# A change to a kernel

A Trainium2 kernel in raw Bass. Each change is traced through the code before it is run; then its result is given, and at the end why.

## The inputs

From the reference program:

~~~python
kernel_name = 'mk_xattn_ffn_d2_seqx_r8_9a0997'
~~~

The reference program's inputs, by name, type and shape:

~~~text
x: float32 [8, 256, 128]
ctx_1024: float32 [8, 256, 128]
L0_xattn_wq: float32 [128, 128]
L0_xattn_bq: float32 [128]
L0_xattn_wk: float32 [128, 128]
L0_xattn_bk: float32 [128]
L0_xattn_wv: float32 [128, 128]
L0_xattn_bv: float32 [128]
L0_xattn_wo: float32 [128, 128]
L0_xattn_bo: float32 [128]
L0_ffn_w1: float32 [512, 128]
L0_ffn_conv_w: float32 [512, 1, 3]
L0_ffn_conv_b: float32 [512]
L0_ffn_w2: float32 [128, 512]
L1_xattn_Wq: float32 [128, 1024]
L1_xattn_bq: float32 [1024]
L1_xattn_Wk: float32 [128, 1024]
L1_xattn_bk: float32 [1024]
L1_xattn_Wv: float32 [128, 1024]
L1_xattn_bv: float32 [1024]
L1_xattn_Wo: float32 [1024, 128]
L1_xattn_bo: float32 [128]
L1_ffn_gate_kernel: float32 [128, 16]
L1_ffn_gate_bias: float32 [16]
L1_ffn_w_gate: float32 [16, 128, 64]
L1_ffn_w_up: float32 [16, 128, 64]
L1_ffn_w_down: float32 [16, 64, 128]
L1_ffn_sw_gate: float32 [128, 128]
L1_ffn_sw_up: float32 [128, 128]
L1_ffn_sw_down: float32 [128, 128]
~~~

## The kernel

This version passes the check below. Parts that the changes do not touch are left out, as marked.

~~~python
from contextlib import ExitStack
import numpy as np
import concourse.bass as bass
from concourse import mybir
F32 = mybir.dt.float32
BF16 = mybir.dt.bfloat16
ALU = mybir.AluOpType
ACT = mybir.ActivationFunctionType
AX = mybir.AxisListType
P = 128
B, S = 8, 256
T = S // P
H0, D0 = 16, 8
WIN = 64
NB = S // WIN
KEYS = 2 * WIN
QT = 32
KT = WIN + QT
HG = 4
PARTS = 3
COMBOS = [(0, 0), (0, 1), (1, 0), (0, 2), (2, 0), (1, 1)]
ROWS = len(COMBOS) * D0
# ... lines 23 to 28 stand in the diff
RING = 3
AHEAD = 5
TOPK, GROUPS, TOPG, GSCALE = 4, 4, 2, 2.5
EG = E // GROUPS
LN_EPS, Q_EPS = 1e-5, 1e-5
# ... lines 34 to 38 left out
SCALE1 = float(D1) ** -0.5
INPUTS = ["x", "ctx", "ctxT", "w0", "columns", "bo", "w1", "w2", "Wq", "Wk", "Wv", "Wo", "bo1",
          "gk", "gb", "mg", "mu", "md"]
COUNT = {"x_in": 16, "ctxT_in": 16, "ctx_in": 16, "qk_rows": 16 * 2 * len(COMBOS), "max_rows": 32, "out_st": 16,
         "xres": 1, "xnT_ps": 1, "xnT_sb": 1, "qk_ps": 1, "qk_sb": 4, "split_r": 1, "split_mid": 1, "parts": 1,
         "v_ps": 1, "v_sb": 1, "s_ps": 8, "rowmax": 8, "maxT_ps": 1, "max_hi": 1, "max_lo": 1,
         "st_ps": 8, "probs": 8, "pv_ps": NB, "rden": 2, "o_div": 2, "op_ps": 1, "x1": 1, "x1_kept": 1,
         "q1_max": 1, "q1_clip": 1, "q1_rec": 1, "q1_s": 1, "q1_inv": 1, "q1_big": 2, "q1_int": 1, "q1T_ps": 1, "q1b_ps": 1,
# ... lines 47 to 53 stand in the diff
for _p in ("l1", "l2", "l3", "l4"):
    COUNT.update({_p + "_st": T, _p + "_mv": T, _p + "_ve": 1, _p + "_rs": 1, _p + "_xn": T})
def layers_kernel(nc, a, out):
    ctx = ExitStack()
    with ctx:
        def sb(name, shape, dt=F32):
            return ctx.enter_context(nc.sbuf_tensor(name, shape, dt))
        def ps(name, shape, dt=F32):
            return ctx.enter_context(nc.psum_tensor(name, shape, dt))
        sem = {n: ctx.enter_context(nc.semaphore(n)) for n in COUNT}
        loaded = {n: ctx.enter_context(nc.semaphore("ld_" + n)) for n in ("l0", "queries", "keys", "ffn", "l1", "sums", "moe")}
        s_fill = ctx.enter_context(nc.semaphore("s_fill"))
        s_const = ctx.enter_context(nc.semaphore("s_const"))
        s_setv = ctx.enter_context(nc.semaphore("s_setv"))
        s_setp = ctx.enter_context(nc.semaphore("s_setp"))
# ... lines 69 to 75 stand in the diff
                if b >= 0:
                    eng.wait_ge(sem[name], b * n + (n if k is None else k + 1))
            else:
                eng.wait_ge(sem[name], b * n + (n if k is None else k + 1))
        w0 = sb("w0_s", [P, 4, P])
        wq, wk, wv, wo = (w0[:, i, :] for i in range(4))
        columns = sb("columns_s", [P, 3 + 4 * HC + 3 * C1])
# ... lines 83 to 87 left out
        bo, bo1 = sb("bo_s", [P, P]), sb("bo1_s", [P, P])
        w1, w2 = sb("w1_s", [P, HC * P]), sb("w2_s", [P, HC * P])
        w1q, w2q = sb("w1q", [P, HC * P], BF16), sb("w2q", [P, HC * P], BF16)
# ... lines 91 to 102 stand in the diff
        mask_s = sb("mask_s", [P, T, KT], BF16)
        mask_t = sb("mask_t", [P, 2, WIN], BF16)
        denom = sb("denom", [P, HG, HG * D0])
        pick = sb("pick", [96, EC, 2, M1], BF16)
        mhalf, eps = sb("mhalf", [P, T]), sb("eps", [P, T])
# ... lines 108 to 110 left out
        ctxT = sb("ctxT_s", [P, WIN + S])
        ctx_all = sb("ctx_all", [P, B, S])
        xn = {p: sb(p + "_xn_s", [P, T, P]) for p in ("l1", "l2", "l3", "l4")}
# ... lines 114 to 117 left out
        xnT = sb("xnT", [P, S])
        qk = sb("qk", [P, 2, S])
        rem = sb("rem", [P, 2, S])
        parts = sb("parts_s", [P, PARTS, 2, S], BF16)
        Q = sb("Q", [ROWS + 2, H0, S], BF16)
        K = sb("K", [ROWS + 2, H0, WIN + S], BF16)
        V = sb("V", [P, NB, H0 // HG, HG, HG * D0])
# ... lines 125 to 129 left out
        x1, x1k = sb("x1_s", [P, T, P]), sb("x1k_s", [P, T, P])
# ... lines 131 to 140 left out
        int2 = sb("int2", [P, HC, S], BF16)
        x2 = sb("x2_s", [P, T, P])
        x2res = sb("x2res_s", [P, T, P])
# ... lines 144 to 150 stand in the diff
        x4T = sb("x4T", [P, S])
        lth = sb("lth", [P, T, E])
# ... lines 153 to 160 left out
        cparts = sb("cparts", [P, T, PARTS, 32], BF16)
# ... lines 162 to 167 left out
        A = [ps(f"A{i}", [P, 512]) for i in range(2)]
        O = ps("O", [P, 2, S])
        F = [ps(f"F{i}", [P, 512]) for i in range(2)]
        MB = [ps(f"M{i}", [P, 512]) for i in range(3)]
        R = [MB[0], MB[1], F[0]]
        CB = [MB[2][:, :], O[:, :, :].rearrange("p a s -> p (a s)")]
        Y = F[1]
# ... lines 175 to 180 stand in the diff
        MOE_LOADS = [(gk, "gk"), (mg, "mg"), (mu, "mu"), (md, "md")]
        N_L0 = 16 * 3
        N_FFN = 16 * len(FFN_LOADS)
# ... lines 184 to 191 stand in the diff
                eng.dma_start(t_[tuple([slice(None)] * len(t_.shape))], a[n]).then_inc(loaded[group], 16)
        def wait_made(eng, sem_, steps, name):
            eng.wait_ge(sem_, len(steps) - steps[::-1].index(name))
# ... lines 195 to 203 stand in the diff
                have(sp, "xres", b - 1)
                have(sp, "l1_xn", b - 1)
                sp.dma_start(x_s[:, :, :], a["x"][b].rearrange("(t p) d -> p t d", p=P)).then_inc(sem["x_in"], 16)
            def load_ctxT(b):
                have(sp, "v_ps", b - 1)
                sp.dma_start(ctxT[:, WIN:], a["ctxT"][b]).then_inc(sem["ctxT_in"], 16)
            def load_ctx(b):
                have(sp, "g_ps", b - 1)
                sp.dma_start(ctxn[:, :, :], a["ctx"][b].rearrange("(t p) d -> p t d", p=P)).then_inc(sem["ctx_in"], 16)
            def spread_parts(b):
# ... lines 214 to 228 stand in the diff
                    sp.dma_start(Q[ROWS + part:ROWS + part + 1, :, :], nhl[:, part, :]).then_inc(sem["max_rows"], 16)
            def store(b):
# ... lines 231 to 246 stand in the diff
                if nxt2:
                    load_x(t + 2)
                    load_ctxT(t + 2)
                if nxt:
                    load_ctx(t + 1)
                if nxt:
# ... lines 253 to 272 stand in the diff
                iteration(t)
            iteration(B - 2, nxt2=False)
            iteration(B - 1, nxt=False, nxt2=False)
# ... lines 276 to 278 left out
        def _(pool):
            done = [0]
            def step(ins):
                assert done[0] < len(CONSTS)
                done[0] += 1
                ins.then_inc(s_const, 1)
                pool.wait_ge(s_const, done[0])
            def make_idents():
                for m_, name in ((ident, "ident"), (identb, "identb")):
                    wait_made(pool, s_fill, FILLS, name)
                    step(pool.affine_select(out=m_[:, :], in_=m_[:, :], compare_op=ALU.not_equal, fill=1.0, base=0,
                                            pattern=[[-1, P]], channel_multiplier=1))
            def make_masks():
                wait_made(pool, s_fill, FILLS, "mask_s")
# ... lines 293 to 309 left out
            def make_pick():
                wait_made(pool, s_fill, FILLS, "pick")
                for k in range(PARTS):
                    m_ = pick[32 * k:32 * k + 32, :, :, :]
                    step(pool.affine_select(out=m_, in_=m_, compare_op=ALU.is_equal, fill=0.0, base=0,
                                            pattern=[[-2, EC], [-1, 2], [0, M1]], channel_multiplier=1))
                assert done[0] == len(CONSTS), done[0]
            def norm(p, b):
                have(pool, p + "_mv", b)
                pool.tensor_tensor(lve[p][:, :], lmv[p][:, :, 1], eps[:, :], ALU.add).then_inc(sem[p + "_ve"], 1)
                have(pool, p + "_ve", b)
                have(pool, p + "_xn", b - 1)
                pool.tensor_tensor(lrs[p][:, :], lve[p][:, :], mhalf[:, :], ALU.pow).then_inc(sem[p + "_rs"], 1)
            def residual(b):
                have(pool, "x_in", b)
                have(pool, "x1", b - 1)
                pool.tensor_tensor(xres[:, :, :], x_s[:, :, :], bo[:, None, :].broadcast_to([P, T, P]), ALU.add)\
                    .then_inc(sem["xres"], 1)
            def split_rem(b):
                have(pool, "qk_sb", b)
                pool.tensor_tensor(rem[:, :, :], qk[:, :, :], parts[:, 0, :, :], ALU.subtract).then_inc(sem["split_r"], 1)
            def split_low(b):
                have(pool, "split_mid", b)
                pool.tensor_tensor(parts[:, 2, :, :], rem[:, :, :], parts[:, 1, :, :], ALU.subtract)\
                    .then_inc(sem["parts"], 1)
# ... lines 335 to 345 left out
            def iteration(t, stage1=True, stage2=True, nxt=True, nxt2=True):
# ... lines 347 to 355 left out
                if nxt:
                    residual(t + 1)
                if stage2:
# ... lines 359 to 374 stand in the diff
                iteration(t)
            iteration(B - 2, nxt2=False)
            iteration(B - 1, nxt=False, nxt2=False)
            iteration(B, stage1=False, nxt=False, nxt2=False)
        @block.scalar
        def _(act):
            def front(b):
# ... lines 382 to 387 stand in the diff
                for high in (True, False):
                    for i, (bias, scale) in enumerate(((bqs[:, :], SCALE0), (bk, 1.0))):
                        nc.scalar.activation(parts[:, 0, i, :] if high else qk[:, i, :],
                                             proj_bank(b)[:, S * i:S * i + S],
                                             ACT.Identity, bias=bias, scale=scale).then_inc(sem["qk_sb"], 1)
            def split_mid(b):
                have(act, "split_r", b)
                nc.scalar.activation(parts[:, 1, :, :], rem[:, :, :], ACT.Copy).then_inc(sem["split_mid"], 1)
            def spread_mid(b, i):
                have(act, "split_mid", b)
                have(act, "st_ps", b - 1)
                c = len(COMBOS) - 1
                dst = Q[D0 * c:D0 * c + D0, :, :] if i == 0 else K[D0 * c:D0 * c + D0, :, WIN:]
                act.dma_start(dst, parts[:, 1, i, :]).then_inc(sem["qk_rows"], 16)
            def exps(b, first, last):
                for k in range(first, last):
                    n = k // 2
                    have(act, "st_ps", b, k)
                    have(act, "pv_ps", b, n - 2) if n >= 2 else have(act, "pv_ps", b - 1, n + 2)
                    nc.scalar.activation(PT[:, n % 2, 8 * (k % 2):8 * (k % 2) + 8, :].rearrange("p h q -> p (h q)"),
                                         A[k % 2][:, :], ACT.Exp).then_inc(sem["probs"], 1)
# ... lines 409 to 435 left out
            def gram(b):
                have(act, "g_ps", b)
                have(act, "p_ps", b - 1)
                nc.scalar.activation(G[:, :], F[0][:, 0:P], ACT.Copy).then_inc(sem["g_sb"], 1)
            def gram_values(b, k):
                have(act, "p_ps", b, k)
                have(act, "m_ps", b - 1)
                nc.scalar.activation(PG[:, 4 * k:4 * k + 4, :].rearrange("p h j -> p (h j)"), F[1 - k % 2][:, :],
                                     ACT.Copy).then_inc(sem["p_sb"], 1)
# ... lines 445 to 452 left out
            def logits(b):
                have(act, "lg_ps", b)
                have(act, "gate", b - 1)
                nc.scalar.activation(lth[:, :, :].rearrange("p t e -> p (t e)"), MB[1][:, 0:T * E], ACT.Tanh,
                                     scale=0.5).then_inc(sem["lg_th"], 1)
# ... lines 458 to 467 left out
            def moe(b):
# ... lines 469 to 472 left out
                nc.scalar.activation(cT[:, :], MB[2][0:96, 0:P].bitcast(BF16), ACT.Copy).then_inc(sem["cT_sb"], 1)
                weights(b, 0)
                weights(b, 1)
                for c in range(AHEAD, MC):
# ... lines 477 to 494 stand in the diff
                if nxt:
                    front(t + 1)
# ... lines 497 to 534 left out
                    experts(t - 1, 1)
                if stage2:
# ... lines 537 to 550 stand in the diff
            iteration(B - 1, nxt=False)
            iteration(B, stage1=False, nxt=False)
        @block.tensor
        def _(pe):
            def front(b):
                have(pe, "l1_xn", b)
                have(pe, "q1b_sb", b - 2)
                for t in range(T):
                    last = pe.transpose(proj_bank(b)[:, P * t:P * t + P], xn["l1"][:, t, :], ident[:, :])
                last.then_inc(sem["xnT_ps"], 1)
            def values_proj(b):
                have(pe, "ctxT_in", b)
                have(pe, "probs", b - 1)
                for n in range(NB):
# ... lines 565 to 567 left out
            def qk_proj(b):
                have(pe, "xnT_sb", b)
                bank = proj_bank(b)
                pe.matmul(bank[:, 0:S], wq, xnT[:, :], start=True, stop=True)
                pe.matmul(bank[:, S:2 * S], wk, ctxT[:, WIN:], start=True, stop=True).then_inc(sem["qk_ps"], 1)
            def row_scores(b, first, last):
                if first == 0:
                    have(pe, "qk_rows", b)
                for k in range(first, last):
                    t, hg = k // 4, k % 4
                    bank = A[(k + 1) % 2]
# ... lines 579 to 594 left out
            def max_rows(b):
                have(pe, "rowmax", b)
                pe.transpose(A[1][0:H0 * T, 0:P], mx[:, :, :].rearrange("p h t -> p (h t)"), ident[:, :])\
                    .then_inc(sem["maxT_ps"], 1)
# ... lines 599 to 613 left out
                last.then_inc(sem["st_ps"], 1)
# ... lines 615 to 632 left out
            def out_proj(b):
                have(pe, "o_div", b)
                for t in range(T):
                    last = pe.matmul(O[:, 0, P * t:P * t + P], oT[:, P * t:P * t + P], wo, start=True, stop=True)
                last.then_inc(sem["op_ps"], 1)
# ... lines 638 to 681 left out
            def gram(b):
# ... lines 683 to 687 left out
                last.then_inc(sem["g_ps"], 1)
            def gram_values(b, k):
# ... lines 690 to 694 left out
                pe.matmul(F[1 - k % 2][:, :], G[:, :], BV[:, 4 * k:4 * k + 4, :], start=True, stop=True)\
                    .then_inc(sem["p_ps"], 1)
            def mix(b, first, last):
                if first == 0:
                    have(pe, "p_sb", b)
                    have(pe, "m_b", b - 1)
# ... lines 701 to 709 stand in the diff
                have(pe, "qk_sb", b + 2) if not isinstance(b, int) or b < B - 2 else None
                for t in range(T):
# ... lines 712 to 730 left out
            def gate_up(b, c):
# ... lines 732 to 737 left out
                bank = R[c % RING]
# ... lines 739 to 803 left out
            def setup_bo():
                pe.matmul(O[:, 0, 0:P], bv.broadcast_to([P, P]), wo, start=True, stop=True).then_inc(s_bias, 1)
            def setup_products(first, last):
                pe.wait_ge(loaded["keys"], 16) if first == 0 else pe.wait_ge(loaded["l1"], N_L1)
# ... lines 808 to 814 stand in the diff
                        c = 4 * (k % 2) + i
                        for odd in range(2):
                            p0 = D1 * odd
                            last = pe.matmul(pair[odd][:, P * i:P * i + P], lhs[p0:p0 + D1, c, :], rhs[p0:p0 + D1, c, :],
                                             start=True, stop=True, skip_group_check=True)
                    last.then_inc(s_setp, 1)
# ... lines 821 to 845 stand in the diff
                    mix(t - 1, 0, 2)
# ... lines 847 to 854 stand in the diff
                if stage1:
                    for k in range(2):
# ... lines 857 to 876 left out
                if stage1:
                    values(t, 2)
                    values(t, 3, 0, 1)
                if stage2:
# ... lines 881 to 888 stand in the diff
                    turn3(t - 1)
                if nxt:
# ... lines 891 to 902 left out
                if stage2:
                    logits(t - 1)
                    gate_up(t - 1, 0)
# ... lines 906 to 931 stand in the diff
            iteration(B - 1, nxt=False)
            iteration(B, stage1=False, nxt=False)
        @block.vector
        def _(dve):
            v = nc.vector
            setv = [0]
            def step(ins):
                setv[0] += 1
                ins.then_inc(s_setv, 1)
            def norm_stats(p, src, b, after=None):
                for t in range(T):
                    if after:
                        have(dve, after, b, t)
                    v.bn_stats(lst[p][:, t, :], src[:, t, :]).then_inc(sem[p + "_st"], 1)
# ... lines 946 to 948 left out
            def norm_apply(p, src, b):
                have(dve, p + "_rs", b)
                for t in range(T):
                    v.tensor_scalar(xn[p][:, t, :], src[:, t, :], lmv[p][:, t, 0:1], lrs[p][:, t:t + 1],
                                    ALU.subtract, ALU.mult).then_inc(sem[p + "_xn"], 1)
            def front(b):
                have(dve, "x_in", b)
                norm_stats("l1", x_s, b)
            def front_apply(b):
                have(dve, "xnT_ps", b - 1)
                norm_apply("l1", x_s, b)
            def values_in(b):
                have(dve, "v_ps", b)
                have(dve, "pv_ps", b - 1)
                src = A[0][:, :].rearrange("p (w h d) -> p w h d", h=HG, d=D0)
                dst = V[:, :, :, :, :].rearrange("p n g h c -> p (n g) (h c)")
# ... lines 965 to 989 left out
            def add1(b):
                have(dve, "op_ps", b)
                have(dve, "xres", b)
                have(dve, "x1_kept", b - 1)
                v.tensor_tensor(x1[:, :, :], O[:, 0, :].rearrange("p (t d) -> p t d", t=T), xres[:, :, :], ALU.add)\
                    .then_inc(sem["x1"], 1)
            def ffn_norm(b):
                have(dve, "x1", b)
                norm_stats("l2", x1, b)
            def ffn_max(b):
                have(dve, "l2_xn", b)
                v.tensor_reduce(am1[:, :], xn["l2"][:, :, :], AX.X, ALU.max, apply_absolute_value=True)\
                    .then_inc(sem["q1_max"], 1)
# ... lines 1003 to 1014 left out
                    v.tensor_scalar(big1[:, t, :], xn["l2"][:, t, :], s1[:, t:t + 1], MAGIC, ALU.mult, ALU.add)\
# ... lines 1016 to 1041 left out
            def ffn_quant2(b):
# ... lines 1043 to 1054 left out
                v.tensor_scalar(s2[:, :], rc2[:, :], 127.0, None, ALU.mult).then_inc(sem["q2_s"], 1)
# ... lines 1056 to 1067 left out
            def add2(b):
                have(dve, "f_ps", b)
                have(dve, "q2_inv", b)
                have(dve, "x1_kept", b)
                have(dve, "x2res", b - 1)
# ... lines 1073 to 1081 stand in the diff
                v.tensor_copy(M[:, :], MB[0][:, 0:P]).then_inc(sem["m_sb"], 1)
            def norm3(b):
                norm_stats("l3", x2, b, "x2")
            def attend(b):
                have(dve, "a_ps", b)
                have(dve, "x2res", b)
                for t in range(T):
                    v.tensor_tensor(x3[:, t, :], MB[2][:, P * t:P * t + P], x2res[:, t, :], ALU.add).then_inc(sem["x3"], 1)
                norm_stats("l4", x3, b, "x3")
            def route(b, rows, quant):
# ... lines 1092 to 1124 left out
                for t in range(T):
                    ins = v.tensor_tensor(emask[:, t, 0:E].rearrange("p (g e) -> p g e", g=GROUPS),
# ... lines 1127 to 1155 left out
            def gate(b, c):
# ... lines 1157 to 1159 left out
                v.scalar_tensor_tensor(out=ga[:, c % RING, :], in0=gth[:, c % RING, :], scalar=1.0,
                                       in1=R[c % RING][:, 0:S], op0=ALU.add, op1=ALU.mult).then_inc(sem["m_a"], 1)
            def gate_by_up(b, c):
# ... lines 1163 to 1166 left out
                else:
                    v.scalar_tensor_tensor(out=inter[:, c, :], in0=ga[:, c % RING, :], scalar=0.5,
                                           in1=R[c % RING][:, S:2 * S], op0=ALU.mult, op1=ALU.mult).then_inc(sem["m_b"], 1)
# ... lines 1170 to 1175 left out
            def put(name, ap, value):
                made.append(name)
                v.memset(ap, value).then_inc(s_fill, 1)
            def fill_first():
                put("mhalf", mhalf[:, :], -0.5)
                put("eps", eps[:, :], LN_EPS)
# ... lines 1182 to 1201 stand in the diff
                v.tensor_tensor(bo[:, :], bo[:, :], O[:, 0, 0:P], ALU.add).then_inc(s_bias, 1)
            def setup_queries():
                dve.wait_ge(loaded["queries"], 16)
                step(v.tensor_reduce(qsum[:, :], Wq[:, :, :], AX.X, ALU.add))
                dve.wait_ge(s_setv, 1)
                step(v.tensor_tensor(qshift[:, :], bq1, qsum[:, :], ALU.subtract))
                dve.wait_ge(s_setv, 2)
                step(v.tensor_scalar(qsum[:, :], qshift[:, :], 1.0 / P, None, ALU.mult))
                dve.wait_ge(s_setv, 3)
# ... lines 1211 to 1213 left out
            def setup_magnitudes():
                dve.wait_ge(loaded["ffn"], N_FFN)
                for i, w_ in enumerate((w1, w2)):
# ... lines 1217 to 1224 stand in the diff
                dve.wait_ge(s_setv, setv[0])
            def setup_weights():
                for i, w_ in enumerate((w1, w2)):
                    step(v.tensor_scalar(w_[:, :], w_[:, :], wrec[:, i:i + 1], MAGIC, ALU.mult, ALU.add))
                dve.wait_ge(s_setv, setv[0])
                for w_ in (w1, w2):
                    step(v.tensor_scalar(w_[:, :], w_[:, :], MAGIC, 1.0, ALU.subtract, ALU.min))
                dve.wait_ge(s_setv, setv[0])
                for w_, q_ in ((w1, w1q), (w2, w2q)):
                    step(v.tensor_scalar(q_[:, :], w_[:, :], -1.0, None, ALU.max))
                step(v.memset(hs[:, :, 0:1], 0.0))
# ... lines 1236 to 1283 stand in the diff
                if stage1:
                    attn_out(t, 0)
# ... lines 1286 to 1304 left out
                if stage2:
# ... lines 1306 to 1312 left out
                    for c in range(AHEAD, MC):
                        gate(t - 1, c)
                        if nxt:
                            row_max(t + 1, c - 1)
# ... lines 1317 to 1352 stand in the diff
            iteration(B - 2, nxt2=False)
            iteration(B - 1, nxt=False, nxt2=False)
# ... lines 1355 to 1392 left out
~~~

## The check

Each version is built for the chip and then run in the instruction-level simulator with its race detector on. The run must end, and the outputs must be finite and agree with the reference within bounds. A version can fail by a data race, a semaphore race, a deadlock, NaN or inf, wrong values, a read of memory that it has not written, or a refusal by the build. The simulator fills memory that was never written with NaN and refuses most reads of bytes that still belong to an earlier tile.

## Change 1, to the kernel above

~~~diff
--- before.py
+++ after.py
@@ -23,6 +23,7 @@
 HC = 4
 H1, D1 = 16, 64
 C1 = H1 * D1 // P
+BSTEP = P + 2 * B
 E, M1 = 16, 64
 EC = E * M1 // P
 MC = EC + 1
@@ -47,7 +48,7 @@
          "q1T_sb": 1, "q1b_sb": 1, "h_ps": 2, "h_sb": 2, "c_mid": HC, "c_left": HC, "c_all": HC, "th": 2, "silu": 2,
          "hT_ps": 2, "q2_max": 2, "q2_clip": 1, "q2_rec": 1, "q2_s": 1, "q2_inv": 1, "q2b_ps": 1, "q2b_sb": 1,
          "q2_big": T, "q2_int": T, "f_ps": T, "x2": T, "x2res": 1,
-         "g_ps": 1, "g_sb": 1, "p_ps": 4, "p_sb": 4, "u_slot": 1, "m_ps": 1, "m_sb": 1,
+         "g_ps": 1, "g_sb": 1, "p_ps": 4, "p_sb": 4, "m_ps": 1, "m_sb": 1,
          "x3T_ps": 1, "x3T_sb": 1, "a_ps": 1, "x3": T, "x4T_ps": 1, "x4T_sb": 1,
          "lg_ps": 1, "lg_th": 1, "gate": 21, "cT_ps": 1, "cT_sb": 1,
          "gu_ps": MC, "cb_ps": EC // 2, "cb_sb": EC // 2, "g_th": MC, "m_a": MC, "m_b": MC, "m_c": EC, "y_ps": 1, "out_sb": 1}
@@ -69,7 +70,8 @@
         s_seta = ctx.enter_context(nc.semaphore("s_seta"))
         s_gate2 = ctx.enter_context(nc.semaphore("s_gate2"))
         s_bias = ctx.enter_context(nc.semaphore("s_bias"))
-        s_rows = ctx.enter_context(nc.semaphore("s_rows"))
+        s_fix = ctx.enter_context(nc.semaphore("s_fix"))
+        s_fixr = ctx.enter_context(nc.semaphore("s_fixr"))
         def have(eng, name, b, k=None):
             n = COUNT[name]
             if isinstance(b, int):
@@ -91,12 +93,13 @@
         wabs, wmean, wrec = sb("wabs", [P, 2]), sb("wmean", [P, 2]), sb("wrec", [P, 2])
         Wq, Wk, Wv, Wo = (sb(n, [P, C1, P]) for n in ("Wq_s", "Wk_s", "Wv_s", "Wo_s"))
         qsum, qshift = sb("qsum", [P, C1]), sb("qshift", [P, C1])
-        bkd, bvd = sb("bkd", [P, C1, H1]), sb("bvd", [P, C1, H1])
+        bkd, bvd = sb("bkd", [P, C1 * BSTEP]), sb("bvd", [P, C1 * BSTEP])
         AT, BV = sb("AT", [P, H1, P]), sb("BV", [P, H1, P])
-        csum = sb("csum", [P, B])
-        uflat, pflat = sb("uflat", [B, H1 * P]), sb("pflat", [B, H1 * P])
-        urow, prow = sb("urow", [H1, B, P]), sb("prow", [H1, B, P])
-        arow, brow, brow_n = sb("arow", [H1, P]), sb("brow", [H1, P]), sb("brow_n", [H1, P])
+        csum = sb("csum", [P, (2 * H1 - 1) * B])
+        own = sb("own", [P, B])
+        usum, psum, psum_b = sb("usum", [P, P]), sb("psum", [P, P]), sb("psum_b", [P, P])
+        arow, brow, brow_n = sb("arow", [P, P]), sb("brow", [P, P]), sb("brow_n", [P, P])
+        bown, pown = sb("bown", [P, B, P]), sb("pown", [P, B, P])
         gk, gb, gbh = sb("gk_s", [P, E]), sb("gb_s", [P, E]), sb("gbh", [P, E])
         mg, mu, md = (sb(n, [P, MC, P]) for n in ("mg_s", "mu_s", "md_s"))
         ident, identb, ones = sb("ident", [P, P]), sb("identb", [P, P], BF16), sb("ones", [P, P])
@@ -144,7 +147,6 @@
         ctxn = sb("ctxn", [P, T, P])
         G = sb("G", [P, P])
         PG = sb("PG", [P, H1, P])
-        uslot = sb("uslot", [H1, P])
         M = sb("M", [P, P])
         x3T = sb("x3T", [P, S])
         x3 = sb("x3_s", [P, T, P])
@@ -175,6 +177,8 @@
         OV = [O[:, 0, :], MB[2][:, 0:S]]
         def proj_bank(b):
             return A[1] if isinstance(b, int) and b == 0 else MB[1]
+        def product_banks(k):
+            return (MB[0], MB[2]) if k % 2 == 0 else F
         block = ctx.enter_context(nc.Block())
         FFN_LOADS = [(w1, "w1"), (w2, "w2")]
         L1_LOADS = [(Wv, "Wv"), (Wo, "Wo")]
@@ -184,8 +188,8 @@
         N_L1 = 16 * len(L1_LOADS)
         N_SUMS = 16 * 2
         N_MOE = 16 * (len(MOE_LOADS) + 1)
-        FILLS = ["mhalf", "eps", "pad", "ident", "identb", "K_empty", "mask_s", "mask_t", "K", "V", "denom", "ones",
-                 "pick", "cparts"] + ["denom_own"] * HG
+        FILLS = ["mhalf", "eps", "pad", "ident", "identb", "mask_s", "mask_t", "K", "K_empty", "denom", "ones",
+                 "cparts"] + ["denom_own"] * HG + ["V", "pick"]
         CONSTS = ["ident", "identb"] + ["mask_s"] * 10 + ["mask_t"] * 3 + ["pick"] * PARTS
         def load(eng, group, tensors):
             for t_, n in tensors:
@@ -195,9 +199,8 @@
         SV_WQ = 3 + C1
         SV_ABS = SV_WQ + 2
         SV_SCALES = SV_ABS + 2
-        SV_BD = SV_SCALES + 12 + 7
-        SV_ROWS = SV_BD + 3
-        SV_END = SV_ROWS + 9
+        SV_BD = SV_SCALES + 12 + 9
+        SA_AT, SA_BV = 1 + 4, 1 + 8
         @block.sync
         def _(sp):
             def load_x(b):
@@ -214,15 +217,18 @@
                 have(sp, "st_ps", b - 1)
                 for part, made in enumerate(("qk_sb", "split_mid", "parts")):
                     have(sp, made, b, 0)
-                    for c, (pq, _) in enumerate(COMBOS[:-1]):
-                        if pq == part:
-                            sp.dma_start(Q[D0 * c:D0 * c + D0, :, :], parts[:, pq, 0, :]).then_inc(sem["qk_rows"], 16)
+                    queries(b, part)
                     if part == 0:
                         have(sp, "qk_sb", b, 1)
-                    for c, (_, pk) in enumerate(COMBOS[:-1]):
-                        if pk == part:
-                            sp.dma_start(K[D0 * c:D0 * c + D0, :, WIN:], parts[:, pk, 1, :])\
-                                .then_inc(sem["qk_rows"], 16)
+                    keys(b, part)
+            def queries(b, part):
+                for c, (pq, _) in enumerate(COMBOS[:-1]):
+                    if pq == part:
+                        sp.dma_start(Q[D0 * c:D0 * c + D0, :, :], parts[:, pq, 0, :]).then_inc(sem["qk_rows"], 16)
+            def keys(b, part):
+                for c, (_, pk) in enumerate(COMBOS[:-1]):
+                    if pk == part:
+                        sp.dma_start(K[D0 * c:D0 * c + D0, :, WIN:], parts[:, pk, 1, :]).then_inc(sem["qk_rows"], 16)
             def spread_max(b):
                 have(sp, "max_lo", b)
                 for part in range(2):
@@ -231,16 +237,12 @@
                 have(sp, "out_sb", b)
                 sp.dma_start(out[b].rearrange("(t p) d -> p t d", p=P), y[:, :, :]).then_inc(sem["out_st"], 16)
             load_x(0)
-            load(sp, "l0", [(w0, "w0"), (columns, "columns")])
-            sp.dma_start(bo[:, :], a["bo"].partition_broadcast(P)).then_inc(loaded["l0"], 16)
+            load(sp, "l0", [(w0, "w0")])
             wait_made(sp, s_fill, FILLS, "pad")
             load_ctxT(0)
+            load(sp, "l0", [(columns, "columns")])
+            sp.dma_start(bo[:, :], a["bo"].partition_broadcast(P)).then_inc(loaded["l0"], 16)
             wait_made(sp, s_fill, FILLS, "K")
-            def regroup():
-                sp.wait_ge(s_setv, SV_ROWS + 8)
-                for src, dst in ((uflat, urow), (pflat, prow)):
-                    for b_ in range(B):
-                        sp.dma_start(dst[:, b_, :], src[b_:b_ + 1, :]).then_inc(s_rows, 16)
             def iteration(t, nxt=True, nxt2=True, stage2=True):
                 if nxt:
                     spread_parts(t + 1)
@@ -253,20 +255,34 @@
                     spread_max(t + 1)
                 if stage2:
                     store(t - 1)
-            spread_parts(0)
+            have(sp, "qk_sb", 0, 0)
+            queries(0, 0)
+            load_ctxT(1)
+            have(sp, "split_mid", 0)
+            queries(0, 1)
+            keys(0, 1)
+            load_x(1)
+            have(sp, "parts", 0)
+            queries(0, 2)
+            keys(0, 2)
+            load_ctx(0)
             sp.dma_start(bo1[:, :], a["bo1"].partition_broadcast(P)).then_inc(loaded["sums"], 16)
             sp.dma_start(ctx_all[:, :, :], a["ctxT"].rearrange("b p s -> p b s")).then_inc(loaded["sums"], 16)
-            load_x(1)
-            load_ctxT(1)
-            load_ctx(0)
             spread_max(0)
-            spread_parts(1)
+            load(sp, "moe", MOE_LOADS)
+            sp.dma_start(gb[:, :], a["gb"].partition_broadcast(P)).then_inc(loaded["moe"], 16)
+            have(sp, "st_ps", 0)
+            have(sp, "qk_sb", 1, 0)
+            queries(1, 0)
+            have(sp, "split_mid", 1)
+            queries(1, 1)
+            keys(1, 1)
+            have(sp, "parts", 1)
+            queries(1, 2)
+            keys(1, 2)
             load_x(2)
             load_ctxT(2)
             load_ctx(1)
-            load(sp, "moe", MOE_LOADS)
-            sp.dma_start(gb[:, :], a["gb"].partition_broadcast(P)).then_inc(loaded["moe"], 16)
-            regroup()
             spread_max(1)
             iteration(1)
             with sp.Fori(2, B - 2) as t:
@@ -359,16 +375,30 @@
                     weigh(t - 1)
                 if nxt2:
                     norm("l1", t + 2)
+            def own_rows():
+                pool.wait_ge(s_fix, 5)
+                pool.tensor_tensor(psum_b[:, :], psum[:, :], brow_n[:, :], ALU.add).then_inc(s_fixr, 1)
+                pool.wait_ge(s_setv, SV_BD)
+                which = own[:, :, None].broadcast_to([P, B, P])
+                pool.tensor_tensor(bown[:, :, :], brow[:, None, :].broadcast_to([P, B, P]), which, ALU.mult).then_inc(s_fixr, 1)
+                pool.wait_ge(s_fixr, 1)
+                pool.tensor_tensor(pown[:, :, :], psum_b[:, None, :].broadcast_to([P, B, P]), which, ALU.mult)\
+                    .then_inc(s_fixr, 1)
             make_idents()
             norm("l1", 0)
             make_masks()
             split_rem(0)
-            split_low(0)
-            make_pick()
             pool.wait_ge(s_bias, 2)
             residual(0)
+            split_low(0)
             norm("l1", 1)
-            iteration(0, stage2=False)
+            make_pick()
+            split_rem(1)
+            split_low(1)
+            norm("l2", 0)
+            residual(1)
+            norm("l1", 2)
+            own_rows()
             pool.wait_ge(loaded["sums"], N_SUMS)
             iteration(1)
             with pool.Fori(2, B - 2) as t:
@@ -382,6 +412,10 @@
                 have(act, "xnT_ps", b)
                 have(act, "qk_ps", b - 1)
                 nc.scalar.activation(xnT[:, :], proj_bank(b)[:, 0:S], ACT.Copy).then_inc(sem["xnT_sb"], 1)
+            def spread_keys(b, first, last):
+                for c in range(first, last):
+                    if COMBOS[c][1] == 0:
+                        act.dma_start(K[D0 * c:D0 * c + D0, :, WIN:], parts[:, 0, 1, :]).then_inc(sem["qk_rows"], 16)
             def proj(b):
                 have(act, "qk_ps", b)
                 have(act, "qk_rows", b - 1)
@@ -477,18 +511,28 @@
                     experts(b, c)
                     if c in (AHEAD, AHEAD + 2):
                         weights(b, (c - AHEAD) // 2 + 2)
+            nc.scalar.preload_act_table_set("exp_and_others")
             load(act, "queries", [(Wq, "Wq")])
             load(act, "keys", [(Wk, "Wk")])
             act.wait_ge(loaded["l0"], N_L0)
             nc.scalar.activation(bqs[:, :], bq, ACT.Copy, scale=SCALE0).then_inc(s_seta, 1)
             act.wait_ge(s_seta, 1)
-            def setup():
-                for k in range(8):
+            def setup(first, last):
+                for k in range(2 * first, 2 * last):
                     r, odd = k // 2, k % 2
-                    act.wait_ge(s_setp, (1, 2, 4, 5)[r])
+                    act.wait_ge(s_setp, r + 1)
                     dst = (AT if r < 2 else BV)[:, 8 * (r % 2) + odd:8 * (r % 2) + 8:2, :]
-                    nc.scalar.activation(dst, (MB if r % 2 == 0 else F)[odd][:, :].rearrange("p (h j) -> p h j", j=P), ACT.Copy, scale=SCALE1 if k < 4 else 1.0)\
-                        .then_inc(s_seta, 1)
+                    nc.scalar.activation(dst, product_banks(r)[odd][:, :].rearrange("p (h j) -> p h j", j=P), ACT.Copy,
+                                         scale=SCALE1 if k < 4 else 1.0).then_inc(s_seta, 1)
+            def bias_rows():
+                act.wait_ge(s_setp, 6)
+                nc.scalar.activation(arow[:, :], MB[1][:, 0:P], ACT.Copy, scale=SCALE1).then_inc(s_fix, 1)
+                nc.scalar.activation(brow[:, :], MB[1][:, P:2 * P], ACT.Copy).then_inc(s_fix, 1)
+                nc.scalar.activation(brow_n[:, :], MB[1][:, P:2 * P], ACT.Copy, scale=float(S)).then_inc(s_fix, 1)
+            def sum_rows():
+                act.wait_ge(s_setp, 7)
+                nc.scalar.activation(usum[:, :], MB[0][:, 0:P], ACT.Copy).then_inc(s_fix, 1)
+                nc.scalar.activation(psum[:, :], MB[0][:, P:2 * P], ACT.Copy).then_inc(s_fix, 1)
             def iteration(t, stage1=True, stage2=True, nxt=True):
                 if stage2:
                     ffn_in(t - 1)
@@ -537,14 +581,31 @@
                     moe(t - 1)
             front(0)
             proj(0)
-            load(act, "ffn", FFN_LOADS)
-            load(act, "l1", L1_LOADS)
+            wait_made(act, s_fill, FILLS, "K")
+            have(act, "qk_sb", 0, 1)
+            spread_keys(0, 0, 3)
             split_mid(0)
-            wait_made(act, s_fill, FILLS, "K")
+            spread_keys(0, 3, ROWS // D0)
             spread_mid(0, 0)
             spread_mid(0, 1)
-            setup()
-            iteration(0, stage2=False)
+            load(act, "l1", L1_LOADS)
+            load(act, "ffn", FFN_LOADS)
+            setup(0, 2)
+            front(1)
+            setup(2, 3)
+            proj(1)
+            setup(3, 4)
+            split_mid(1)
+            exps(0, 0, 2 * NB)
+            have(act, "qk_sb", 1, 1)
+            spread_keys(1, 0, ROWS // D0)
+            spread_mid(1, 0)
+            spread_mid(1, 1)
+            gram(0)
+            for k in range(4):
+                gram_values(0, k)
+            bias_rows()
+            sum_rows()
             iteration(1)
             with act.Fori(2, B - 1) as t:
                 iteration(t)
@@ -701,9 +762,10 @@
                 for h in range(first, last):
                     pe.matmul(MB[0][:, 0:P], AT[:, h, :], PG[:, h, :], start=(h == 0), stop=False)
                 if last == H1:
-                    have(pe, "u_slot", b)
-                    pe.matmul(MB[0][:, 0:P], uslot[:, :], brow[:, :], start=False, stop=False)
-                    pe.matmul(MB[0][:, 0:P], arow[:, :], prow[:, b, :], start=False, stop=True).then_inc(sem["m_ps"], 1)
+                    if isinstance(b, int) and b == 0:
+                        pe.wait_ge(s_fixr, 3)
+                    pe.matmul(MB[0][:, 0:P], usum[:, :], bown[:, b, :], start=False, stop=False)
+                    pe.matmul(MB[0][:, 0:P], arow[:, :], pown[:, b, :], start=False, stop=True).then_inc(sem["m_ps"], 1)
             def turn3(b):
                 have(pe, "l3_xn", b)
                 have(pe, "q1b_sb", b)
@@ -808,7 +870,7 @@
                 pe.wait_ge(s_setv, SV_WQ)
                 for k in range(first, last):
                     lhs, rhs = (Wk, Wq) if k < 2 else (Wv, Wo)
-                    pair = MB if k % 2 == 0 else F
+                    pair = product_banks(k)
                     if k >= 2:
                         pe.wait_ge(s_seta, 2 * k - 1)
                     for i in range(4):
@@ -821,25 +883,22 @@
             def setup_scales():
                 pe.wait_ge(s_setv, SV_ABS)
                 wait_made(pe, s_fill, FILLS, "denom_own")
-                pe.matmul(MB[2][:, 0:2], ones[:, :], wabs[:, :], start=True, stop=True).then_inc(s_setp, 1)
+                have(pe, "qk_sb", 1)
+                pe.matmul(MB[1][:, 0:2], ones[:, :], wabs[:, :], start=True, stop=True).then_inc(s_setp, 1)
             def setup_bias_rows():
-                pe.wait_ge(s_seta, 9)
                 pe.wait_ge(s_setv, SV_BD)
                 for i, (d_, w_) in enumerate(((bkd, Wq), (bvd, Wo))):
                     for c in range(C1):
-                        last = pe.matmul(MB[1][0:H1, P * i:P * i + P], d_[:, c, :], w_[:, c, :], start=(c == 0),
+                        last = pe.matmul(MB[1][:, P * i:P * i + P], d_[:, P * c:P * c + P], w_[:, c, :], start=(c == 0),
                                          stop=(c == C1 - 1))
                 last.then_inc(s_setp, 1)
             def setup_sum_rows():
-                pe.wait_ge(s_setv, SV_ROWS)
-                for k in range(8):
-                    src = AT if k < 4 else BV
-                    bank = MB[k % 2]
-                    if k >= 2:
-                        pe.wait_ge(s_setv, SV_ROWS + k - 1)
-                    pe.matmul(bank[0:B, :], csum[:, :], src[:, 4 * (k % 4):4 * (k % 4) + 4, :], start=True, stop=True)\
-                        .then_inc(s_setp, 1)
-                pe.wait_ge(s_setv, SV_ROWS + 8)
+                for i, w_ in enumerate((AT, BV)):
+                    for h in range(H1):
+                        at = B * (H1 - 1 - h)
+                        last = pe.matmul(MB[0][:, P * i:P * i + P], csum[:, at:at + P], w_[:, h, :], start=(h == 0),
+                                         stop=(h == H1 - 1))
+                last.then_inc(s_setp, 1)
             def iteration(t, stage1=True, stage2=True, nxt=True):
                 if stage2:
                     ffn_in(t - 1)
@@ -847,8 +906,6 @@
                     ffn_up(t - 1)
                     mix(t - 1, 2, 5)
                 if nxt:
-                    if not stage2:
-                        pe.wait_ge(s_setv, SV_ROWS)
                     front(t + 1)
                 if stage2:
                     mix(t - 1, 5, 8)
@@ -881,8 +938,6 @@
                     ffn_down(t - 1)
                 if stage1:
                     values(t, 3, 1, 2)
-                    if not stage2:
-                        pe.wait_ge(s_seta, 9)
                     gram(t)
                 if stage2:
                     mix(t - 1, 12, H1)
@@ -906,26 +961,50 @@
                     gate_up(t - 1, 1)
                 if stage2:
                     experts(t - 1, t + 1 if nxt else None)
-                elif nxt:
-                    wait_made(pe, s_const, CONSTS, "pick")
-                    setup_sum_rows()
-                    row_scores(t + 1, 0, 8)
-                    max_rows(t + 1)
+            def first_iteration():
+                for k in range(4):
+                    key_scores(0, k)
+                pe.wait_ge(s_bias, 2)
+                pe.wait_ge(s_seta, SA_BV)
+                values(0, 0)
+                key_scores(0, 4)
+                key_scores(0, 5)
+                values(0, 1)
+                key_scores(0, 6)
+                key_scores(0, 7)
+                values(0, 2)
+                values(0, 3)
+                gram(0)
+                values_proj(1)
+                out_proj(0)
+                for k in range(4):
+                    gram_values(0, k)
+                pe.wait_ge(s_setv, SV_SCALES)
+                setup_bias_rows()
+                setup_sum_rows()
+                row_scores(1, 0, 8)
+                max_rows(1)
+                wait_made(pe, s_const, CONSTS, "pick")
+                pe.wait_ge(s_fix, 5)
             wait_made(pe, s_const, CONSTS, "identb")
             front(0)
             pe.wait_ge(loaded["l0"], N_L0)
+            have(pe, "ctxT_in", 0)
+            pe.matmul(proj_bank(0)[:, S:2 * S], wk, ctxT[:, WIN:], start=True, stop=True)
+            have(pe, "xnT_sb", 0)
+            pe.matmul(proj_bank(0)[:, 0:S], wq, xnT[:, :], start=True, stop=True).then_inc(sem["qk_ps"], 1)
             values_proj(0)
-            qk_proj(0)
             setup_bo()
             setup_products(0, 2)
             wait_made(pe, s_const, CONSTS, "mask_t")
             row_scores(0, 0, 8)
             max_rows(0)
+            front(1)
+            setup_products(2, 3)
+            qk_proj(1)
+            setup_products(3, 4)
             setup_scales()
-            setup_products(2, 4)
-            setup_bias_rows()
-            pe.wait_ge(s_setv, SV_SCALES)
-            iteration(0, stage2=False)
+            first_iteration()
             iteration(1)
             with pe.Fori(2, B - 1) as t:
                 iteration(t)
@@ -1073,9 +1152,6 @@
                 for t in range(T):
                     v.scalar_tensor_tensor(out=x2[:, t, :], in0=F[1][:, P * t:P * t + P], scalar=iv2[:, t:t + 1],
                                            in1=x1k[:, t, :], op0=ALU.mult, op1=ALU.add).then_inc(sem["x2"], 1)
-            def mix_in(b):
-                have(dve, "m_ps", b - 1)
-                v.tensor_copy(uslot[:, :], urow[:, b, :]).then_inc(sem["u_slot"], 1)
             def mix_out(b):
                 have(dve, "m_ps", b)
                 have(dve, "a_ps", b - 1)
@@ -1182,20 +1258,20 @@
                 put("pad", ctxT[:, 0:WIN], 0.0)
                 put("ident", ident[:, :], 0.0)
                 put("identb", identb[:, :], 0.0)
-            def fill_masks():
-                put("K_empty", K[:, :, 0:WIN], 0.0)
                 put("mask_s", mask_s[:, :, :], 0.0)
                 put("mask_t", mask_t[:, :, :], 0.0)
-            def fill_rest():
                 put("K", K[32:ROWS + 2, :, WIN:], 1.0)
-                put("V", V[:, :, :, :, :], 0.0)
+            def fill_small():
+                put("K_empty", K[:, :, 0:WIN], 0.0)
                 put("denom", denom[:, :, :], 0.0)
                 put("ones", ones[:, :], 1.0)
-                put("pick", pick[:, :, :, :], 1.0)
                 put("cparts", cparts[:, :, :, :], 0.0)
                 wait_made(dve, s_fill, FILLS, "cparts")
                 for h in range(HG):
                     put("denom_own", denom[:, h, D0 * h:D0 * h + D0], 1.0)
+            def fill_rest():
+                put("V", V[:, :, :, :, :], 0.0)
+                put("pick", pick[:, :, :, :], 1.0)
                 assert made == FILLS
             def setup_bo():
                 dve.wait_ge(s_bias, 1)
@@ -1217,8 +1293,8 @@
                     step(v.tensor_reduce(wabs[:, i:i + 1], w_[:, :], AX.X, ALU.add, apply_absolute_value=True))
                 assert setv[0] == SV_ABS
             def setup_scales():
-                dve.wait_ge(s_setp, 3)
-                step(v.tensor_scalar(wmean[:, :], MB[2][:, 0:2], 1.0 / (HC * P * P), Q_EPS, ALU.mult, ALU.max))
+                dve.wait_ge(s_setp, 5)
+                step(v.tensor_scalar(wmean[:, :], MB[1][:, 0:2], 1.0 / (HC * P * P), Q_EPS, ALU.mult, ALU.max))
                 dve.wait_ge(s_setv, setv[0])
                 step(v.reciprocal(wrec[:, :], wmean[:, :]))
                 assert setv[0] == SV_SCALES
@@ -1236,48 +1312,32 @@
                 step(v.memset(hs[:, :, S + 1:S + 2], 0.0))
                 for r_ in (gsum, emask, repg, repe):
                     step(v.memset(r_[:, :, :], GONE))
-                step(v.memset(bkd[:, :, :], 0.0))
-                step(v.memset(bvd[:, :, :], 0.0))
+                step(v.memset(bkd[:, :], 0.0))
+                step(v.memset(bvd[:, :], 0.0))
+                step(v.memset(csum[:, :], 0.0))
                 dve.wait_ge(s_setv, setv[0])
                 for d_, b_ in ((bkd, bk1), (bvd, bv1)):
-                    flat = d_[:, :, :].rearrange("p c h -> p (c h)")
+                    blocks = d_[:, :].rearrange("p (c x) -> p c x", x=BSTEP)
                     for half in range(2):
                         rows = slice(D1 * half, D1 * half + D1)
-                        step(v.tensor_copy(flat[rows, half:half + (H1 + 2) * (C1 - 1) + 1:H1 + 2], b_[rows, :]))
+                        step(v.tensor_copy(blocks[rows, :, B * half:B * half + B],
+                                           b_[rows, :, None].broadcast_to([D1, C1, B])))
                 dve.wait_ge(loaded["sums"], N_SUMS)
-                step(v.tensor_reduce(csum[:, :], ctx_all[:, :, :], AX.X, ALU.add))
-                assert setv[0] == SV_BD
-            def setup_bias_rows():
-                dve.wait_ge(s_setp, 6)
-                step(v.tensor_scalar(arow[:, :], MB[1][0:H1, 0:P], SCALE1, None, ALU.mult))
-                step(v.tensor_copy(brow[:, :], MB[1][0:H1, P:2 * P]))
-                step(v.tensor_scalar(brow_n[:, :], MB[1][0:H1, P:2 * P], float(S), None, ALU.mult))
-                assert setv[0] == SV_ROWS, setv[0]
-            def setup_sum_rows():
-                for k in range(8):
-                    dve.wait_ge(s_setp, 7 + k)
-                    step(v.tensor_copy((uflat if k < 4 else pflat)[:, 4 * P * (k % 4):4 * P * (k % 4) + 4 * P],
-                                       MB[k % 2][0:B, :]))
-            def setup_rows():
-                dve.wait_ge(s_rows, 16 * 2 * B)
-                dve.wait_ge(s_setv, setv[0])
-                step(v.tensor_tensor(prow[:, :, :], prow[:, :, :], brow_n[:, None, :].broadcast_to([H1, B, P]), ALU.add))
-                dve.wait_ge(s_setv, setv[0])
-                assert setv[0] == SV_END
+                step(v.tensor_reduce(csum[:, B * (H1 - 1):B * H1], ctx_all[:, :, :], AX.X, ALU.add))
+                step(v.tensor_reduce(own[:, :], ident[:, :].rearrange("p (h b) -> p b h", b=B), AX.X, ALU.add))
+                assert setv[0] == SV_BD, setv[0]
             def iteration(t, stage1=True, stage2=True, nxt=True, nxt2=True, second=False):
                 if nxt:
                     front_apply(t + 1)
                 if stage2:
                     ffn_take(t - 1)
                 if second:
-                    setup_rows()
                     dve.wait_ge(loaded["moe"], N_MOE)
                     step(v.tensor_scalar(gbh[:, :], gb[:, :], 0.5, None, ALU.add))
                     dve.wait_ge(s_setv, setv[0])
                 if stage2:
                     ffn_conv(t - 1, 0)
                     ffn_conv(t - 1, 1)
-                    mix_in(t - 1)
                     ffn_silu(t - 1, 0)
                     ffn_silu(t - 1, 1)
                     ffn_quant2(t - 1)
@@ -1317,36 +1377,48 @@
                         gate_by_up(t - 1, c)
                         if stage1 and c == AHEAD:
                             ffn_quant(t)
-                else:
-                    ffn_max(t)
-                    ffn_quant(t)
-                    setup_sum_rows()
-                    for k in range(8):
-                        row_max(t + 1, k)
                 if nxt:
                     max_parts(t + 1)
                 if nxt2:
                     front(t + 2)
                 if stage2:
                     finish(t - 1)
+            def first_iteration():
+                attn_out(0, 0)
+                attn_out(0, 1)
+                values_in(1)
+                add1(0)
+                ffn_norm(0)
+                row_max(1, 0)
+                row_max(1, 1)
+                norm_apply("l2", x1, 0)
+                ffn_max(0)
+                ffn_quant(0)
+                for k in range(2, 8):
+                    row_max(1, k)
+                max_parts(1)
+                front(2)
             fill_first()
             front(0)
-            fill_masks()
+            fill_small()
             front_apply(0)
-            fill_rest()
             dve.wait_ge(loaded["l0"], N_L0)
             setup_queries()
+            setup_bo()
+            fill_rest()
+            wait_made(dve, s_fill, FILLS, "V")
             values_in(0)
-            setup_bo()
-            setup_magnitudes()
-            for k in range(8):
+            front(1)
+            for k in range(4):
+                row_max(0, k)
+            front_apply(1)
+            for k in range(4, 8):
                 row_max(0, k)
             max_parts(0)
+            setup_magnitudes()
             setup_scales()
             setup_weights()
-            setup_bias_rows()
-            front(1)
-            iteration(0, stage2=False)
+            first_iteration()
             iteration(1, second=True)
             with dve.Fori(2, B - 2) as t:
                 iteration(t)
~~~

### Trace

1. The diff, hunk by hunk.
- BSTEP = 128+16 = 144; `u_slot` leaves COUNT; `s_rows` becomes `s_fix` and `s_fixr`.
- Buffers: bkd/bvd [P,1152], csum [P,248], own, usum/psum/psum_b, arow/brow/brow_n [P,P], bown/pown [P,8,P]. uflat, pflat, urow, prow and uslot go.
- `product_banks`: (MB0,MB2) or F. FILLS is reordered. SV_BD = 36; SA_BV = 9.
- Sync: queries and keys are split, loads reordered, `regroup` dropped.
- Pool: `own_rows`, a new prologue. Scalar: `spread_keys`, `bias_rows`, `sum_rows`, a table preload, a new prologue.
- Tensor: mix tail, scales in MB1, new row products, `first_iteration`, and a prologue that splits the two b=0 projections.
- Vector: fills, setup and `first_iteration` rearranged.

2. Space. Growth: bkd/bvd 8192 B, csum 960, own 32, usum/psum/psum_b 1536, bown/pown 8192. Removed: uflat/pflat 16384, urow/prow 8192, uslot 512. The total shrinks per partition.

3. Do the padded operands stay in bounds and select the right rows? csum is filled at columns 120..127. For h=0 the slice is 120:248, putting the sums at rows 0..7; for h=7 it is 64:192, rows 56..63; for h=15 it is 0:128, rows 120..127. So row 8h+b holds head h, batch b. In bkd, block c starts at 144c and the slice at 128c, so offset 16c: c=0 gives rows 0..15, c=7 reads 896:1024 with its block at 1008..1023. Neighbour blocks fall outside each slice. `own` sums ident over h, giving 1 where p%8 equals b. Then usum against `bown[:, b, :]` yields the old per-batch product, and pown = (psum+brow_n)·own likewise. The values agree.

4. Counts. s_setv after SV_SCALES=15: six weight steps, two hs edges and four fills make 12; two bias memsets, csum memset, four copies and two reduces make 9. That is 36 = SV_BD. s_setp: products 1..4, scales 5, bias rows 6, sum rows 7, matching `act.wait_ge(s_setp, r + 1)`, `dve.wait_ge(s_setp, 5)`, 6 and 7. s_seta ends at 1+8 = 9. qk_rows for one batch: five query DMAs, two keys on sync, three from `spread_keys`, two from `spread_mid`, 12 in all, equal to 2·6.

5. FILLS reorder: the put order is mhalf, eps, pad, ident, identb, mask_s, mask_t, K, K_empty, denom, ones, cparts, four denom_own, V, pick, equal to the list. K_empty now follows the masks, so the mask wait no longer covers it for `row_scores(0)`. What does? `wait_made(dve, s_fill, FILLS, "cparts")` precedes `front_apply(0)`, whose l1_xn the tensor engine awaits in `front(0)`. V is covered by `wait_made(dve, s_fill, FILLS, "V")`; pick by the s_const wait before iteration 1.

6. Bank reuse after setup. Products 2 write MB0/MB2 after s_seta ≥ 3, products 3 write F after ≥ 5. `values(0, 0)` and gram follow SA_BV = 9. Scales write MB1 after `have(pe, "qk_sb", 1)`, meaning 8, so all four reads of MB1 by proj(1) are done. Bias rows wait SV_SCALES, after the vector read of MB1. Sum rows use MB0, whose last read is within s_seta 9. The final `pe.wait_ge(s_fix, 5)` precedes iteration 1's writes to MB0 and MB1.

7. The split projection for b=0. `proj_bank(0)` is A[1], [P,512] fp32, exactly one bank. Transposes fill columns 0:256 and raise xnT_ps. Then the tensor engine waits for l0 and ctxT_in and issues `pe.matmul(proj_bank(0)[:, S:2 * S], wk, ctxT[:, WIN:], start=True, stop=True)`, before `have(pe, "xnT_sb", 0)`. Scalar's `front(0)` waits only xnT_ps, then reads `proj_bank(b)[:, 0:S]`, the same bank, all four quadrants. Does anything order this read with that matmul? The matmul's waits are l0 and ctxT_in, neither raised by that read; the read waits xnT_ps, raised before the matmul. Nothing does. The old `qk_proj` waited xnT_sb before both matmuls.

8. Could timing keep them apart? Scalar also waits for l0, does one tiny bqs copy, then the read; the tensor engine waits for the same l0 and ctxT, which is queued ahead of columns and bo. Both start shortly after the last l0 load, so they can overlap. The Trainium skill's PSUM page says a TensorE write and a ScalarE read of one bank and quadrant collide even at disjoint columns, with wrong data on the reader. Bytes are disjoint, so only a bank-level rule reports it; the check's list of races includes bank conflicts.

9. Does that matmul also harm the transposed data? start=True clears bits, not data, and the later wq matmul overwrites 0:256 only after xnT_sb. Ignoring the collision, values survive.

10. Deadlock walk. Tensor front(1) needs l1_xn 1, from vector `front_apply(1)` after row_max 0..3, fed by row_scores(0) issued earlier. That needs pool norm l1 1 after `residual(0)`, which waits s_bias 2 from vector setup_bo, issued earlier. x_in 1 needs split_mid 0, xres 0 and l1_xn 0, all upstream. Scalar setup(2,3) and proj(1) alternate in the same order as the tensor engine's products and qk_proj(1). In exps, k=4 needs pv_ps 0; `values(0, 0)` comes after key score 3. Setup bias rows need SV_BD, which needs sums, loaded before spread_max(0). No cycle appears in the printed lines.

11. Pool `own_rows`: s_fixr ≥ 1 is met by psum_b's completion, issued first; each Q7 core takes instructions in order and completion needs all eight, so the next cannot complete first. brow is covered by s_fix 5, own by SV_BD. The mix tail waits s_fixr 3 at b=0; usum and arow are covered by s_fix 5.

12. WAR on K for b=1: scalar `spread_keys(1, ...)` follows exps(0), which waited st_ps through 8. ctxT is reloaded after v_ps 0, later on the tensor queue than the wk matmul. Both hold.

13. Weighing: the arithmetic, counts and waits hold, and the one unclosed place is the unordered tensor write beside scalar's read of bank A[1]. A detector that goes by bytes alone would let it through, and left-out lines hide whether same-bank sharing occurs elsewhere. `preload_act_table_set` is not described by the Trainium skill. The forecast is a PSUM bank conflict in the prologue.

Verdict before the run: it fails with a data race (chance of passing: 41 in 100).

### Result

The version failed with a data race.

~~~text
PsumBankConflict: PSUM bank conflict (core 0): Activation READ(A1) and the earlier PE WRITE(A1) both use PSUM bank 1, partitions 0-31, and nothing orders them: the earlier instruction is PE instruction #3 and engine Activation is only synchronized with PE instructions through #2.
Prior Instruction I-1330 :  PE Matmult wait:S[ctxT_in]>=16 out=[dt.float32@A1_set+256:[[512, 128], [1, 256]]] in=[dt.float32@ctxT_s_set+64:[[320, 128], [1, 256]], dt.float32@w0_s_set+128:[[512, 128], [1, 128]]] start_tensor_calc=True stop_tensor_calc=True tile_size=(128, 128) tile_position=(0, 0) 
Current Instruction I-653 : ACT Activation wait:S[xnT_ps]>=1 out=[dt.float32@xnT_set:[[256, 128], [1, 256]]] in=[dt.float32@A1_set:[[512, 128], [1, 256]], 0, 1, 0] func=ActivationFunctionType.Copy  update:S[xnT_sb]++1
~~~

## Trying a fix

Step 7 found it: PE #3 writes `A1_set+256` unordered with Activation I-653's read of A1. The wk matmul must wait for xnT_sb. A related missing wait: `qk_proj(1)` precedes `values_proj(1)`, with its ctxT_in wait, so it needs its own.

~~~diff
--- before.py
+++ after.py
@@ -991,6 +991,6 @@
             pe.wait_ge(loaded["l0"], N_L0)
             have(pe, "ctxT_in", 0)
+            have(pe, "xnT_sb", 0)
             pe.matmul(proj_bank(0)[:, S:2 * S], wk, ctxT[:, WIN:], start=True, stop=True)
-            have(pe, "xnT_sb", 0)
             pe.matmul(proj_bank(0)[:, 0:S], wq, xnT[:, :], start=True, stop=True).then_inc(sem["qk_ps"], 1)
             values_proj(0)
@@ -1002,4 +1002,5 @@
             front(1)
             setup_products(2, 3)
+            have(pe, "ctxT_in", 1)
             qk_proj(1)
             setup_products(3, 4)
~~~

xnT_sb rises once scalar's read of A[1] ends, so both b=0 projections follow it. The second wait, ctxT_in at 32, orders the wk read of batch 1 behind its load; that load needs only v_ps 0 and earlier sync waits, all upstream of `qk_proj(1)`, so no cycle forms. Counts and space stay. The remaining risk is a further fault hidden by the early stop, in the rearranged prologue or `first_iteration`. Chance of passing: 72 in 100.

The patched version passed the check.

The run confirms that the conflict is gone; it was not run on a chip. Moving the wk matmul below `have(pe, "xnT_sb", 0)` cures it and gives up that matmul's early start. "so it needs its own" is false: `load_ctxT(1)` precedes `load_x(1)` on sync, and both loads span 128 partitions and so use all 16 DMA engines, and by the strongly ordered increments the full `x_in` count, reached before `l1_xn` 1, implies its data landed. On a chip the added `ctxT_in` wait is therefore redundant.

## Why change 1 failed

The deciding rule is on the Trainium skill's PSUM page: two engines on one bank and quadrant collide even at disjoint columns. By that page a chip raises `PSUM_COLLISION`, and the read mostly returns wrong data if the two overlap in time; not run here. Before the change `qk_proj(0)` had its wait on the Scalar copy in front of both matmuls, which protected these lines.

The trace in hindsight. One statement was false: step 8 says the check's list of races includes bank conflicts, but the printed list names a data race and a semaphore race and no bank conflict; that the detector reports one is known only from the message. Step 7 decided it and holds. Recounted and right: SV_BD 36, twelve row DMAs per batch, s_seta 9, s_setp 7, the csum slices, the space sums. The message settles step 13's doubt whether the detector goes by bytes or by banks: it reports the bank for disjoint columns. The patched version keeps the rest of the change and passes, so in the simulator the closures of steps 3 to 6 and 10 to 12 stand. Steps 6 and 10 leaned in part on left-out lines, and the overlap in time in step 8 is likely, not run. The trace did not ask what puts the wk read of `qk_proj(1)` behind `load_ctxT(1)`, when `values_proj(1)`, with its own wait on `ctxT_in`, comes later; the order on the sync queue and the wait for `x_in` do.

To carry over. When a matmul is moved ahead of a wait, check that wait against every read or write by another engine in the same PSUM bank and quadrants, not only in its own columns.
